# A change to a kernel

A Trainium2 kernel in raw Bass. Each change is traced through the code before it is run; then its result is given, and at the end why.

## The inputs

The reference program's inputs, by name, type and shape:

~~~text
L0_attn_x: float32 [4, 1024, 128]
L0_attn_W_in: float32 [256, 128]
L0_attn_W_state: float32 [128, 128]
L0_attn_W_dt: float32 [128, 128]
L0_attn_b_dt: float32 [128]
L0_attn_A_log: float32 [128]
L0_attn_W_C: float32 [128, 128]
L0_attn_D: float32 [128]
L0_attn_W_out: float32 [128, 128]
L0_ffn_gate_w: float32 [128, 8]
L0_ffn_gate_b: float32 [8]
L0_ffn_w1: float32 [8, 128, 512]
L0_ffn_b1: float32 [8, 512]
L0_ffn_w2: float32 [8, 512, 128]
L0_ffn_b2: float32 [8, 128]
L0_ffn_ln_g: float32 [128]
L0_ffn_ln_b: float32 [128]
L1_attn_xw: float32 [128]
L1_attn_rW: float32 [128, 128]
L1_attn_kW: float32 [128, 128]
L1_attn_vW: float32 [128, 128]
L1_attn_gW: float32 [128, 128]
L1_attn_r_la: float32 [64, 128]
L1_attn_r_lb: float32 [128, 64]
L1_attn_r_ll: float32 [128]
L1_attn_k_la: float32 [64, 128]
L1_attn_k_lb: float32 [128, 64]
L1_attn_k_ll: float32 [128]
L1_attn_v_la: float32 [64, 128]
L1_attn_v_lb: float32 [128, 64]
L1_attn_v_ll: float32 [128]
L1_attn_g_la: float32 [64, 128]
L1_attn_g_lb: float32 [128, 64]
L1_attn_g_ll: float32 [128]
L1_attn_d_la: float32 [64, 128]
L1_attn_d_lb: float32 [128, 64]
L1_attn_d_ll: float32 [128]
L1_attn_ln_w: float32 [8]
L1_attn_ln_b: float32 [8]
L1_attn_oW: float32 [128, 128]
L1_attn_init_state: float32 [16, 8, 8]
L1_attn_u: float32 [128]
L1_ffn_wg: float32 [8, 128]
L1_ffn_w1: float32 [8, 256, 128]
L1_ffn_w3: float32 [8, 256, 128]
L1_ffn_w2: float32 [8, 128, 256]
~~~

## The kernel

This version passes the check below. Parts that the changes do not touch are left out, as marked.

~~~python
from contextlib import ExitStack
import concourse.bass as bass
from concourse import mybir
F32 = mybir.dt.float32
F32R = mybir.dt.float32r
I32 = mybir.dt.int32
AX = mybir.AxisListType
ALU = mybir.AluOpType
ACT = mybir.ActivationFunctionType
P = 128
D = 128
NB, SEQ = 4, 1024
TOK = NB * SEQ
TILE = 512
SUB = TILE // P
NT = TOK // TILE
PAIRS = NT // 2
# ... lines 18 to 23 stand in the diff
TEMP = 0.9
# ... lines 25 to 27 left out
TOP = 2
GROUPS = TOK // P
PART_GROUPS = (8, 16, 8)
PARTS = len(PART_GROUPS)
MOST = max(PART_GROUPS)
GROUP0 = [sum(PART_GROUPS[:p]) for p in range(PARTS + 1)]
BODY = 4
UNROLL = 2
PART_TILES = [(g * P * TOP + E * (P - 1)) // P for g in PART_GROUPS]
PART_TILES[-1] += -sum(PART_TILES) % BODY
TILE0 = [sum(PART_TILES[:p]) for p in range(PARTS + 1)]
NTILES = TILE0[PARTS]
LO_ROW = 32
# ... lines 41 to 50 left out
LA = {"r": (0, 0), "k": (0, 1), "v": (1, 0), "g": (1, 1), "d": (2, 0)}
class Steps:
    def __init__(self, eng, sem, before, held=None):
        self.eng, self.sem, self.before, self.held, self.n = eng, sem, before, held, 0
    def step(self, ins):
        ins.then_inc(self.sem, 1)
        self.n += 1
    def settle(self):
        self.eng.wait_ge(self.sem, self.before + self.n)
    def settle_apart(self):
        self.settle()
        self.eng.sem_inc(self.held, 1)
class Layer:
# ... lines 64 to 66 left out
    def sb(self, name, shape, dt=F32):
        return self.ctx.enter_context(self.nc.sbuf_tensor(f"{self.name}_{name}", shape, dt))
    def bank(self, name):
        return self.ctx.enter_context(self.nc.psum_tensor(f"{self.name}_{name}", [P, TILE], F32))
    def sem(self, name):
        self.sems.append(self.nc.alloc_semaphore(name=f"{self.name}_{name}"))
        return self.sems[-1]
# ... lines 74 to 78 left out
def of_tile(x, t):
    return x[:, bass.ds(t * SUB, SUB), :]
def of_group(x, t, s):
    return x[:, bass.ds(t * SUB + s, 1), :].rearrange("p a d -> p (a d)")
# ... lines 83 to 91 stand in the diff
        raw_cols = raw_la[LORA:LORA + COLS, 2, :]
        banks = [L.bank(f"bank{k}") for k in range(8)]
# ... lines 94 to 106 stand in the diff
        squares = [(raw_sq[:, k, :], P, P) for k in range(len(SQUARES))]
        squares += [(raw_la[:, k, :] if k < 2 else raw_la[0:LORA + COLS, k, :], P if k < 2 else LORA + COLS, P) for k in range(3)]
        squares += [(raw_lb[:, k, :] if k < 2 else raw_lb[:, k, 0:LORA], P, P if k < 2 else LORA) for k in range(3)]
        outs = [res["sqT"][:, k, :] for k in range(len(SQUARES))]
# ... lines 111 to 118 stand in the diff
            def small(dst, src):
                sp.dma_start(dst, src).then_inc(small_in, 16)
# ... lines 121 to 128 stand in the diff
            small(res["before"][:, :], ins["const_before"])
            small(res["tile_start"][:, :], ins["const_tile_start"])
            small(res["gate_bias"][:, :], row(ins["L0_ffn_gate_b"]).broadcast_to([P, E]))
# ... lines 132 to 136 left out
            sp.wait_ge(ready, 1)
            sp.dma_start(slots_x.rearrange("(t p) d -> p t d", p=P), res["zeros"][:, :, :].broadcast_to([P, NTILES, D]))\
              .then_inc(later["slots_zeroed"], 16)
            for n, w in (("raw_s1", "L1_ffn_w1"), ("raw_s3", "L1_ffn_w3")):
                sp.dma_start(res[n][:, :, :], ins[w].rearrange("e (c p) h -> p (e c) h", p=P)).then_inc(later["swiglu_in"], 16)
            sp.dma_start(res["raw_s2"][:, :, :], ins["L1_ffn_w2"].rearrange("e h i -> h e i")).then_inc(later["swiglu_in"], 16)
            sp.wait_ge(x_in, 16)
        @block.gpsimd
        def _(pool):
            pool.memset(res["zeros"][:, :, :], 0.0)
            pool.memset(res["ones"][:, :], 1.0).then_inc(ready, 1)
            for n in VECTORS:
                pool.dma_start(raw_cols[COL[n]:COL[n] + 1, :], row(ins[n])).then_inc(vectors_in, 16)
            pool.dma_start(raw_cols[COL_WG:COL_WG + E, :], ins["L1_ffn_wg"]).then_inc(vectors_in, 16)
# ... lines 151 to 165 left out
            pool.tensor_tensor(res["head_centre"][:, :], ident[:, :], res["head_mean"][:, :], ALU.subtract).then_inc(misc, 1)
        @block.scalar
# ... lines 168 to 175 stand in the diff
                extra(raw_sq[:, 2 + k, :], ins[n])
            for q in LORAS:
                pair, half = LA[q]
# ... lines 179 to 187 stand in the diff
        @block.tensor
        def _(pe):
            pe.wait_ge(small_in, 16 * total_small)
            pe.wait_ge(vectors_in, 16 * (len(VECTORS) + 1))
            for k, (src, rows, cols) in enumerate(squares):
                if k >= 8:
                    pe.wait_ge(emptied, k - 7)
                pe.transpose(banks[k % 8][0:cols, 0:rows], src, ident[0:rows, 0:rows]).then_inc(turned, 1)
        @block.vector
        def _(dve):
# ... lines 198 to 213 stand in the diff
                                res["sqT"][:, SQ["vW"], :].rearrange("p (h j) -> p h j", j=HD)[:, :, j:j + 1]
                                .broadcast_to([P, HEADS, HD]))
def swiglu_weights(nc, res, ident, swiglu_in):
# ... lines 217 to 253 stand in the diff
        t1 = L.sb("t1", [P, 1])
        t2 = L.sb("t2", [P, 1])
        t3 = L.sb("t3", [P, 1])
# ... lines 257 to 261 left out
        def _(act):
# ... lines 263 to 266 left out
            act.activation(t3[:, :], t2[:, :], ACT.Ln, bias=1.0).then_inc(acted, 1)
# ... lines 268 to 270 left out
        def _(dve):
            dve.wait_ge(acted, 3)
# ... lines 273 to 279 stand in the diff
    QUADS = [g // SUB for g in PART_GROUPS]
# ... lines 281 to 289 stand in the diff
    base = res["e_temp"] if gelu else res["e_one"]
    with ExitStack() as ctx:
        L = Layer(nc, ctx, name)
# ... lines 293 to 296 left out
        G = object()
        lg, cut, first, mask, weight, gate = (each(n, G, E) for n in ("lg", "cut", "first", "mask", "weight", "gate"))
# ... lines 299 to 306 left out
        picked = each("picked", TOP, G, E)
# ... lines 308 to 333 stand in the diff
        var_ready, rstd_ready = L.sem("var_ready"), L.sem("rstd_ready")
        xn_ready = L.sem("xn_ready")
        xt_ps, xt_copied, xt_used = L.sem("xt_ps"), L.sem("xt_copied"), L.sem("xt_used")
        diff_ready, e2_ready = L.sem("diff_ready"), L.sem("e2_ready")
# ... lines 338 to 351 stand in the diff
        gates_ready = L.sem("gates_ready")
# ... lines 353 to 357 left out
        SENT = [16 * g * TOP for g in PART_GROUPS]
        group = lambda t, p: t[:, GROUP0[p]:GROUP0[p + 1]]
        def run(eng, body, beside, breaks=(), prepare=lambda i: None):
            i = 0
            while i < ITERS:
                n = i
                while n < ITERS - 1 and n > 0 and n not in beside and (n == i or n not in breaks):
# ... lines 365 to 410 stand in the diff
                n = QUAD0[p] + q
                pe.wait_ge(xn_ready, n + 1)
                if p == PARTS - 1:
# ... lines 414 to 417 left out
            def logits(p, q):
                n = QUAD0[p] + q
                pe.wait_ge(xt_copied, QUAD0[p + 1] if counts[p] is side else n + 1)
# ... lines 421 to 424 left out
            def count_tokens(p):
                pe.wait_ge(mask_ready, p + 1)
                chosen = mask[p][:, :, :].rearrange("p g e -> p (g e)")
                w = CW[p]
# ... lines 429 to 496 stand in the diff
                        turn_set(i * 2 + 2, 0, i + 1)
                    for part in beside.get(j, []):
# ... lines 499 to 510 stand in the diff
                    turn_tokens(p, q)
                    if q:
                        logits(p, q - 1)
# ... lines 514 to 519 stand in the diff
                           4: {0: at(logits, 2, 0) + at(logits, 2, 1), 3: at(count_tokens, 2)}},
# ... lines 521 to 541 stand in the diff
                for g in range(q * SUB, (q + 1) * SUB):
                    last = act.activation(back[p][0][:, g, :], back[p][0][:, g, :], ACT.Copy, scale=own[p][:, 0, g:g + 1])
                last.then_inc(lower_scaled, 1)
            def copy_tokens(p, q):
# ... lines 546 to 548 left out
                act.copy(xT[:, n % 2, :], early[p][q][:, :]).then_inc(xt_copied, 1)
            def body(i, first, last, beside, _ready):
# ... lines 551 to 578 stand in the diff
        def _(dve):
            ch = Steps(dve, chain, 0, held)
            def stats(p):
# ... lines 582 to 589 left out
                dve.tensor_scalar(group(ve, p), mv[:, GROUP0[p]:GROUP0[p + 1], 1], EPS, None, ALU.add).then_inc(var_ready, 1)
# ... lines 591 to 639 left out
            def places(p):
# ... lines 641 to 673 left out
                dve.tensor_scalar(index[p][:, :, :], place[p][:, :, :], -1.0, None, ALU.add).then_inc(index_ready, 1)
            def table(p):
# ... lines 676 to 680 left out
                tile_expert = expert[:, LAG + TILE0[p]:LAG + TILE0[p + 1]]
                ch.step(dve.tensor_reduce(tile_expert, ended[:, 0:tiles, :], AX.X, ALU.add))
# ... lines 683 to 688 stand in the diff
                for d in reversed(range(DIGITS - 1)):
                    to = packed[:, d % 2, lo:hi] if d else words[:, lo:hi]
                    ins = dve.scalar_tensor_tensor(to, so_far, float(E), digit(d), ALU.mult, ALU.add)
                    if d:
                        ch.step(ins)
                        ch.settle()
# ... lines 695 to 731 stand in the diff
                gs = range(q * SUB, (q + 1) * SUB)
# ... lines 733 to 740 left out
                if not gelu:
                    xt = x[:, GROUP0[p] + q * SUB:GROUP0[p] + (q + 1) * SUB, :]
                    dve.scalar_tensor_tensor(xt, y[0][:, wide, :], 0.5, xt, ALU.mult, ALU.add).then_inc(combined, 1)
            def norm(p, q):
# ... lines 745 to 757 left out
                dve.tensor_scalar(ve2[p][:, wide], mv2[p][:, wide, 1], EPS, None, ALU.add).then_inc(var2, 1)
            def finish(p, q):
# ... lines 760 to 769 left out
                ch.step(dve.tensor_tensor(y[0][:, wide, :], y[1][:, wide, :], res["post_g"][:, :].rearrange("p (a d) -> p a d", a=1)
                                          .broadcast_to([P, SUB, D]), ALU.mult))
                ch.settle()
                if q == 0:
# ... lines 774 to 787 stand in the diff
# ... lines 788 to 792 left out
# ... lines 793 to 799 stand in the diff
                            5: {2: at(places, 2), 3: at(table, 2)},
                            8: {1: at(gates, 0)},
                            9: {1: at(gates, 1)},
                            10: {1: at(gates, 2)},
                            13: {0: at(combine, 0, 0), 1: at(norm, 0, 0), 2: at(combine, 0, 1), 3: at(norm, 0, 1)},
                            14: {1: at(finish, 0, 0), 3: at(finish, 0, 1)},
# ... lines 806 to 813 stand in the diff
# ... lines 814 to 819 left out
        def _(pool):
# ... lines 821 to 826 left out
            def send(p):
                pool.wait_ge(index_ready, p + 1)
                for g in range(PART_GROUPS[p]):
                    for k in range(TOP):
                        pool.indirect_dma_start(slots_x[:, :], bass.IndirectOffsetOnAxis(index[p][:, k, g:g + 1], 0),
                                                xn[:, GROUP0[p] + g, :], None).then_inc(sent[p], 16)
# ... lines 833 to 836 left out
            def fetch(p, q):
                for g in range(q * SUB, (q + 1) * SUB):
                    for k in range(TOP):
                        pool.indirect_dma_start(back[p][k][:, g, :], None, slots_y[0:TILE0[p + 1] * P, :],
                                                bass.IndirectOffsetOnAxis(index[p][:, k, g:g + 1], 0)).then_inc(came[p][q], 16)
# ... lines 842 to 879 left out
def state_space(nc, x, res, ident):
# ... lines 881 to 883 left out
    with ExitStack() as ctx:
        L = Layer(nc, ctx, "ssm")
# ... lines 886 to 901 left out
        def _(pe):
# ... lines 903 to 927 left out
        def _(act):
# ... lines 929 to 950 left out
        def _(dve):
# ... lines 952 to 1014 left out
        def _(pool):
# ... lines 1016 to 1019 left out
def receptance(nc, x, res, ident, block_diag):
# ... lines 1021 to 1023 left out
    with ExitStack() as ctx:
        L = Layer(nc, ctx, "rwkv")
# ... lines 1026 to 1037 left out
        S = {}
# ... lines 1039 to 1050 left out
        def _(pe):
            with pe.Fori(0, STEPS_OF_TIME) as k:
# ... lines 1053 to 1065 left out
                def expand(n, p):
                    pair, half = LA[p]
# ... lines 1068 to 1125 left out
        def _(act):
# ... lines 1127 to 1172 left out
        def _(dve):
# ... lines 1174 to 1241 left out
                    dve.tensor_tensor(y[b], bank_b[b][:, :], v[b][:, :], ALU.add).then_inc(S["y_done"], 1)
# ... lines 1243 to 1258 left out
        def _(pool):
            with pool.Fori(0, STEPS_OF_TIME) as k:
# ... lines 1261 to 1263 left out
                for n, p in enumerate(LORAS):
                    for b in range(NB):
                        pool.wait_ge(S["scaled"], k * (NP * NB) + n * NB + b + 1)
                        pool.tensor_tensor(q[p][b][:, :], q[p][b][:, :], mid(b), ALU.add).then_inc(S["xin_ready"], 1)
                for j in range(HD):
                    n = k * (HD * NB) + j * NB
                    for b in range(NB):
# ... lines 1271 to 1273 left out
                        pool.tensor_tensor(T(b, 2), tw[b][:, j % 2, 0:TILE], q["r"][b][:, :], ALU.mult).then_inc(S["m_done"], 1)
def store(nc, x, out):
    with ExitStack() as ctx:
        stored = Layer(nc, ctx, "store").sem("stored")
        block = ctx.enter_context(nc.Block())
        @block.sync
        def _(sp):
            sp.dma_start(out.rearrange("b (g p) d -> p (b g) d", p=P), x[:, :, :]).then_inc(stored, 16)
            sp.wait_ge(stored, 16)
def build(nc, ins, out, layers=6):
    with ExitStack() as ctx:
        def sb(name, shape, dt=F32):
            return ctx.enter_context(nc.sbuf_tensor(name, shape, dt))
        x = sb("x", [P, NT * SUB, D])
        ident = sb("ident", [P, P])
        block_diag = sb("block_diag", [P, P])
        res = {}
        for n, shape in (("sqT", [P, len(SQUARES), P]), ("laT", [P, 3, P]), ("lbT", [P, 3, P]),
# ... lines 1292 to 1294 left out
                         ("gate0", [P, E]), ("before", [P, P]), ("ones", [P, P]), ("tile_start", [1, max(PART_TILES)]), ("zeros", [P, 1, D]),
# ... lines 1296 to 1322 stand in the diff
            if layers > 4:
                receptance(nc, x, res, ident, block_diag)
# ... lines 1325 to 1327 left out
_INS = ["L0_attn_x", "L0_attn_W_in", "L0_attn_W_state", "L0_attn_W_dt", "L0_attn_b_dt", "L0_attn_A_log", "L0_attn_W_C",
# ... lines 1329 to 1334 left out
def kernel(**inputs):
# ... lines 1336 to 1341 left out
    given = {n: _np.ascontiguousarray(inputs[n]) for n in _INS}
    given["const_ident"] = _np.eye(P, dtype=_np.float32)
# ... lines 1344 to 1349 stand in the diff
    out = nc.dram_tensor("out_x", (NB, SEQ, D), F32, kind="ExternalOutput").ap()
# ... lines 1351 to 1353 left out
~~~

## The check

Each version is built for the chip and then run in the instruction-level simulator with its race detector on. The run must end, and the outputs must be finite and agree with the reference within bounds. A version can fail by a data race, a semaphore race, a deadlock, NaN or inf, wrong values, a read of memory that it has not written, or a refusal by the build. The simulator fills memory that was never written with NaN and refuses most reads of bytes that still belong to an earlier tile.

## Change 1, to the kernel above

~~~diff
--- before.py
+++ after.py
@@ -18,6 +18,8 @@
 E = 8
 FF = 512
 FI = 256
+WIDE = FF + FF // P
+assert 2 * FI == FF
 HEADS, HD = 16, 8
 LORA = 64
 EPS = 1e-5
@@ -83,9 +85,7 @@
 def setup(nc, ins, x, res, ident, block_diag, slots_x, later):
     with ExitStack() as ctx:
         L = Layer(nc, ctx, "setup")
-        raw1 = L.sb("raw1", [P, E, FF])
-        raw2 = L.sb("raw2", [P, E * FF // P, D])
-        raw_bias = L.sb("raw_bias", [LO_ROW + 1, E * (FF + D)])
+        raw_bias = L.sb("raw_bias", [LO_ROW + 1, E * D])
         raw_sq = L.sb("raw_sq", [P, len(SQUARES), P])
         raw_la = L.sb("raw_la", [P, 3, P])
         raw_lb = L.sb("raw_lb", [P, 3, P])
@@ -94,13 +94,11 @@
         small_in = L.sem("small_in")
         vectors_in = L.sem("vectors_in")
         x_in = L.sem("x_in")
-        gelu_in = [L.sem("gelu_in1"), L.sem("gelu_in2")]
         bias_in = L.sem("bias_in")
         cleared = L.sem("cleared")
         ready = L.sem("ready")
         turned = L.sem("turned")
         emptied = L.sem("emptied")
-        high = L.sem("high")
         split = L.sem("split")
         misc = L.sem("misc")
         block = ctx.enter_context(nc.Block())
@@ -111,8 +109,6 @@
         outs += [res["laT"][:, k, :] if k < 2 else res["laT"][:, k, 0:LORA + COLS] for k in range(3)]
         outs += [res["lbT"][:, k, :] if k < 2 else res["lbT"][0:LORA, k, :] for k in range(3)]
         n_small = len(squares)
-        gelu_parts = [(raw1[:, :, :], res["w1h"][:, :, :], res["w1l"][:, :, :]),
-                      (raw2[:, :, :], res["w2"][:, :, 0, :], res["w2"][:, :, 1, :])]
         total_small = 8 + 2 + (len(SQUARES) - 1 + 2 * len(LORAS) + 1)
         @block.sync
         def _(sp):
@@ -121,8 +117,7 @@
             sp.dma_start(x[:, :, :], ins["L0_attn_x"].rearrange("b (g p) d -> p (b g) d", p=P)).then_inc(x_in, 16)
             sp.wait_ge(cleared, 1)
             for r in (0, LO_ROW):
-                sp.dma_start(raw_bias[r:r + 1, 0:E * FF], ins["L0_ffn_b1"].rearrange("(a e) f -> a (e f)", a=1)).then_inc(bias_in, 16)
-                sp.dma_start(raw_bias[r:r + 1, E * FF:], ins["L0_ffn_b2"].rearrange("(a e) f -> a (e f)", a=1)).then_inc(bias_in, 16)
+                sp.dma_start(raw_bias[r:r + 1, :], ins["L0_ffn_b2"].rearrange("(a e) f -> a (e f)", a=1)).then_inc(bias_in, 16)
             small(ident[:, :], ins["const_ident"])
             small(block_diag[:, :], ins["const_block"])
             small(res["gate0"][:, :], ins["L0_ffn_gate_w"])
@@ -168,8 +163,6 @@
         def _(act):
             def extra(dst, src):
                 act.dma_start(dst, src).then_inc(small_in, 16)
-            act.dma_start(raw1[:, :, :], ins["L0_ffn_w1"].rearrange("e d f -> d e f")).then_inc(gelu_in[0], 16)
-            act.dma_start(raw2[:, :, :], ins["L0_ffn_w2"].rearrange("e (c p) d -> p (e c) d", p=P)).then_inc(gelu_in[1], 16)
             extra(raw_sq[:, 0:2, :], ins["L0_attn_W_in"].rearrange("(a p) d -> p a d", p=P))
             for k, n in enumerate(("L0_attn_W_state", "L0_attn_W_dt", "L0_attn_W_C", "L0_attn_W_out", "L1_attn_rW",
                                    "L1_attn_kW", "L1_attn_vW", "L1_attn_gW", "L1_attn_oW")):
@@ -179,9 +172,9 @@
                 extra(raw_la[half * LORA:(half + 1) * LORA, pair, :], ins[f"L1_attn_{q}_la"])
                 extra(raw_lb[:, pair, half * LORA:(half + 1) * LORA], ins[f"L1_attn_{q}_lb"])
             extra(res["state0"][:, :], ins["L1_attn_init_state"].rearrange("h i j -> (h i) j"))
-            for k, (src, hi, _lo) in enumerate(gelu_parts):
-                act.wait_ge(gelu_in[k], 16)
-                act.copy(hi, src).then_inc(high, 1)
+            act.dma_start(res["w1"][:, :, 0:FF], ins["L0_ffn_w1"].rearrange("e d f -> d e f")).then_inc(later["gelu_in"], 16)
+            act.dma_start(res["w1"][:, :, FF:WIDE], ins["b1_columns"]).then_inc(later["gelu_in"], 16)
+            act.dma_start(res["w2"][:, :, :], ins["L0_ffn_w2"].rearrange("e (c p) d -> p (e c) d", p=P)).then_inc(later["gelu_in"], 16)
             for k, (dst, (src, rows, cols)) in enumerate(zip(outs, squares)):
                 act.wait_ge(turned, k + 1)
                 act.copy(dst, banks[k % 8][0:cols, 0:rows]).then_inc(emptied, 1)
@@ -198,16 +191,13 @@
             dve.memset(raw_bias[:, :], 0.0).then_inc(cleared, 1)
             dve.wait_ge(ready, 1)
             dve.tensor_copy(res["bias_ones"][:, :], res["ones"][0:LO_ROW + 1, :])
-            dve.wait_ge(bias_in, 64)
+            dve.wait_ge(bias_in, 32)
             lo = slice(LO_ROW, LO_ROW + 1)
             dve.tensor_copy(res["bias"][:, :], raw_bias[:, :]).then_inc(split, 1)
             dve.wait_ge(split, 1)
             dve.tensor_tensor(raw_bias[lo, :], raw_bias[lo, :], res["bias"][lo, :].bitcast(F32), ALU.subtract).then_inc(split, 1)
             dve.wait_ge(split, 2)
             dve.tensor_copy(res["bias"][lo, :], raw_bias[lo, :])
-            for k, (src, hi, lo) in enumerate(gelu_parts):
-                dve.wait_ge(high, k + 1)
-                dve.tensor_tensor(lo, src, hi.bitcast(F32), ALU.subtract)
             dve.wait_ge(emptied, n_small)
             for j in range(HD):
                 dve.tensor_copy(res["v_each"][:, j, :].rearrange("p (h i) -> p h i", i=HD),
@@ -217,37 +207,40 @@
     with ExitStack() as ctx:
         L = Layer(nc, ctx, "swiglu_weights")
         banks = [L.bank(f"bank{k}") for k in range(8)]
-        turned, emptied, high = L.sem("turned"), L.sem("emptied"), L.sem("high")
+        turned = L.sem("turned")
+        emptied = [L.sem("emptied_even"), L.sem("emptied_odd")]
         jobs = []
         for half, raw in enumerate(("raw_s1", "raw_s3")):
             for k in range(0, E * FI // P, 4):
                 e = slice(k * P // FI, (k + 4) * P // FI)
-                jobs.append(([res[raw][:, k + j, :] for j in range(4)], res["s13h"][:, e, half, :], res["s13l"][:, e, half, :]))
+                jobs.append(([res[raw][:, k + j, :] for j in range(4)], res["s13"][:, e, half * FI:(half + 1) * FI]))
         for k in range(0, E * FI // P, 4):
             jobs.append(([res["raw_s2"][:, (k + j) // 2, ((k + j) % 2) * P:((k + j) % 2 + 1) * P] for j in range(4)],
-                         res["s2"][:, k:k + 4, 0, :], res["s2"][:, k:k + 4, 1, :]))
+                         res["s2"][:, k:k + 4, :]))
         block = ctx.enter_context(nc.Block())
         def bank_as(k, like):
             return banks[k % 8][:, :].rearrange("p (c d) -> p c d", d=like.shape[-1])
         @block.tensor
         def _(pe):
             pe.wait_ge(swiglu_in, 48)
-            for k, (srcs, _hi, _lo) in enumerate(jobs):
+            for k, (srcs, _dst) in enumerate(jobs):
                 if k >= 8:
-                    pe.wait_ge(emptied, k - 7)
+                    pe.wait_ge(emptied[k % 2], (k - 8) // 2 + 1)
                 for j, src in enumerate(srcs):
                     last = pe.transpose(banks[k % 8][:, j * P:(j + 1) * P], src, ident[:, :])
                 last.then_inc(turned, 1)
         @block.scalar
         def _(act):
-            for k, (_src, hi, _lo) in enumerate(jobs):
+            for k in range(0, len(jobs), 2):
+                dst = jobs[k][1]
                 act.wait_ge(turned, k + 1)
-                act.copy(hi, bank_as(k, hi)).then_inc(high, 1)
+                act.copy(dst, bank_as(k, dst)).then_inc(emptied[0], 1)
         @block.vector
         def _(dve):
-            for k, (_src, hi, lo) in enumerate(jobs):
-                dve.wait_ge(high, k + 1)
-                dve.tensor_tensor(lo, bank_as(k, lo), hi.bitcast(F32), ALU.subtract).then_inc(emptied, 1)
+            for k in range(1, len(jobs), 2):
+                dst = jobs[k][1]
+                dve.wait_ge(turned, k + 1)
+                dve.tensor_copy(dst, bank_as(k, dst)).then_inc(emptied[1], 1)
 def rates(nc, res):
     with ExitStack() as ctx:
         L = Layer(nc, ctx, "rates")
@@ -273,7 +266,7 @@
             dve.scalar_tensor_tensor(t1[:, :], a_log, 0.0, t3[:, :], ALU.max, ALU.add).then_inc(summed, 1)
             dve.wait_ge(summed, 1)
             dve.tensor_scalar(res["neg_rate"][:, :], t1[:, :], RATE_EPS, -1.0, ALU.add, ALU.mult).then_inc(summed, 1)
-def mixture(nc, name, kind, x, res, ident, slots_x, slots_y, slots_zeroed=None):
+def mixture(nc, name, kind, x, res, ident, slots_x, slots_y, slots_zeroed=None, weights_in=None):
     gelu = kind == "gelu"
     F = FF if gelu else FI
     CH = F // P
@@ -281,9 +274,10 @@
     QUAD0 = [g // SUB for g in GROUP0]
     SET = BODY // 2
     ITERS = NTILES // BODY
-    TURN_LAG, LAG, RING = (1, 2, 2) if gelu else (2, 4, 4)
-    DIGITS = LAG + BODY
-    assert ITERS * BODY == NTILES and E ** DIGITS <= 2 ** 24
+    LAG, RING = (1, 2) if gelu else (2, 4)
+    BANKS = BODY
+    DIGITS = UNROLL * BODY
+    assert ITERS * BODY == NTILES and E ** DIGITS <= 2 ** 24 and LAG <= SET
     upto = lambda p: TILE0[p] // BODY
     ROUND = 1.5 * 2 ** 23
     gate_w = res["gate0"][:, :] if gelu else res["cols"][:, COL_WG:COL_WG + E]
@@ -308,26 +302,24 @@
         index = [L.sb(f"index{p}", [P, TOP, PART_GROUPS[p]], I32) for p in range(PARTS)]
         xT = L.sb("xT", [P, 2, TILE])
         ended = L.sb("ended", [1, max(PART_TILES), E])
-        expert = L.sb("expert", [1, LAG + NTILES])
+        expert = L.sb("expert", [1, LAG + NTILES + BODY])
+        expert_int = L.sb("expert_int", [1, NTILES], I32)
         packed = L.sb("packed", [1, 2, ITERS])
         words = L.sb("words", [1, ITERS], I32)
         xs = L.sb("xs", [P, BODY, D])
-        xTh = [L.sb(f"xTh{k}", [P, SET, P], F32R) for k in range(2)]
-        xTl = [L.sb(f"xTl{k}", [P, SET, P], F32R) for k in range(2)]
+        xsT = [L.sb(f"xsT{k}", [P, SET, P]) for k in range(2)]
+        weights = L.sb("weights", [P, BODY, WIDE if gelu else FF])
         hid = L.sb("hid", [P, RING, F])
-        sil = None if gelu else L.sb("sil", [P, 2, F])
-        hTh = L.sb("hTh", [P, RING, F], F32R)
-        hTl = L.sb("hTl", [P, RING, F], F32R)
+        sil = None if gelu else L.sb("sil", [P, BANKS, F])
         ys = [L.sb(f"ys{k}", [P, SET, D]) for k in range(2)]
         st2, mv2, ve2, rstd2 = each("st2", G, 6), each("mv2", G, 2), each("ve2", G), each("rstd2", G)
         back = [[xn[:, k * g:(k + 1) * g, :] for k in range(TOP)] for g in PART_GROUPS[:-1]]
         back.append([t[:, :, :].rearrange("p a b -> p (a b)").rearrange("p (g d) -> p g d", d=D) for t in (hid, xT)])
         turn = L.bank("turn")
-        hb = [L.bank(f"hb{k}") for k in range(2)]
-        tb = [L.bank(f"tb{k}") for k in range(2)]
+        hb = [L.bank(f"hb{k}") for k in range(BANKS)]
         ob = [L.bank(f"ob{k}") for k in range(2)]
         side = L.bank("side")
-        early = [hb, tb + [side, turn], [side, side]]
+        early = [hb[0:2], hb[2:4] + [side, turn], [side, side]]
         counts = [ob[0], ob[1], side]
         CW = [g * E for g in PART_GROUPS]
         chain, held = L.sem("dve_chain"), L.sem("held")
@@ -338,14 +330,13 @@
         mask_ready, counted = L.sem("mask_ready"), L.sem("counted")
         index_ready, table_ready = L.sem("index_ready"), L.sem("table_ready")
         sent = [L.sem(f"sent{p}") for p in range(PARTS)]
-        loaded = L.sem("loaded")
+        loaded = [L.sem(f"loaded{k}") for k in range(2)]
+        weights_ready = [L.sem(f"weights_ready{j}") for j in range(BODY)]
         turned = L.sem("turned")
-        xh_ready, split_done = L.sem("xh_ready"), L.sem("split_done")
+        set_ready = L.sem("set_ready")
         h_ready = L.sem("h_ready")
         sil_ready = L.sem("sil_ready")
         hid_ready = L.sem("hid_ready")
-        h_turned = L.sem("h_turned")
-        hh_ready, hl_ready = L.sem("hh_ready"), L.sem("hl_ready")
         out_ready, y_done = L.sem("out_ready"), L.sem("y_done")
         stored = [L.sem(f"stored{k}") for k in range(2)]
         came = [[L.sem(f"came{p}_{q}") for q in range(QUADS[p])] for p in range(PARTS)]
@@ -365,46 +356,72 @@
                     n += 1
                 if i in breaks:
                     breaks[i]()
-                times = (n - i) // UNROLL
-                if times > 1:
-                    with eng.Fori(0, times) as k:
-                        at = [k * UNROLL + (i + u) for u in range(UNROLL)]
-                        ready = [prepare(a) for a in at]
-                        for a, r in zip(at, ready):
-                            body(a, False, False, {}, r)
-                    i += times * UNROLL
+                turns = (n - i) // UNROLL
+                if turns > 1:
+                    with eng.Fori(0, turns) as k:
+                        ready = prepare(k * UNROLL + i)
+                        for u in range(UNROLL):
+                            body(k * UNROLL + (i + u), False, False, {}, (ready, u))
+                    i += turns * UNROLL
                 else:
-                    body(i, i == 0, i == ITERS - 1, beside.get(i, {}), prepare(i))
+                    body(i, i == 0, i == ITERS - 1, beside.get(i, {}), (prepare(i), 0))
                     i += 1
         @block.sync
         def _(sp):
-            BEHIND = LAG // SET
-            def load(i):
-                sp.dma_start(xs[:, :, :], slots_x[bass.ds(i * (BODY * P), BODY * P), :].rearrange("(j p) d -> p j d", p=P))\
-                  .then_inc(loaded, 16)
-            def store(k, odd, done):
-                sp.wait_ge(y_done, done)
+            SETS = NTILES // SET
+            w1 = res["w1" if gelu else "s13"]
+            def load(k, half):
+                sp.dma_start(xs[:, half * SET:(half + 1) * SET, :],
+                             slots_x[bass.ds(k * (SET * P), SET * P), :].rearrange("(j p) d -> p j d", p=P)).then_inc(loaded[half], 16)
+            def experts_of(i):
+                _, experts = nc.values_load_multi_w_load_instructions(
+                    expert_int[0:1, bass.ds(i * BODY, BODY)], engines=[mybir.EngineType.SP], min_val=0, max_val=E - 1)
+                return experts
+            def fill(j, e):
+                sp.dma_start(weights[:, j, :], w1[:, bass.ds(e, 1), :].rearrange("p a f -> p (a f)")).then_inc(weights_ready[j], 16)
+            def store(k, odd):
+                sp.wait_ge(y_done, k * SET + SET + 2)
                 sp.dma_start(slots_y[bass.ds(k * (SET * P), SET * P), :].rearrange("(j p) d -> p j d", p=P), ys[odd][:, :, :])\
                   .then_inc(stored[odd], 16)
-            def body(i):
-                sp.wait_ge(turned, i * 2 + 2)
-                load(i + 1)
-                for k in range(2):
-                    store(i * 2 + (k - BEHIND), (k - BEHIND) % 2, (i * 2 + (k - BEHIND + 1)) * SET + 2)
+            def body(i, first=False, load_odd=True, load_even=True, fills=True):
+                if load_odd:
+                    sp.wait_ge(turned, i * 2 + 2)
+                    load(i * 2 + 3, 1)
+                if fills:
+                    experts = experts_of(i + 1)
+                for j in range(BODY):
+                    if fills:
+                        sp.wait_ge(hid_ready, i * BODY + (j + 1 + BANKS))
+                        fill(j, experts[j])
+                    if j == 1 and not first:
+                        store(i * 2 - 1, 1)
+                    if j == 2 and load_even:
+                        sp.wait_ge(turned, i * 2 + 3)
+                        load(i * 2 + 4, 0)
+                store(i * 2, 0)
             sp.wait_ge(sent[0], SENT[0])
-            load(0)
-            sp.wait_ge(turned, 2)
-            load(1)
-            for k in range(2 - BEHIND):
-                store(k, k % 2, (k + 1) * SET + 2)
-            with sp.Fori(0, upto(1) - 2) as k:
-                body(k + 1)
-            for p in range(1, PARTS):
-                sp.wait_ge(sent[p], SENT[p])
-                with sp.Fori(0, upto(p + 1) - upto(p)) as k:
-                    body(k + (upto(p) - 1))
-            for k in range((ITERS - 1) * 2 - BEHIND, NTILES // SET):
-                store(k, k % 2, (k + 1) * SET + 2)
+            load(0, 0)
+            load(1, 1)
+            if weights_in:
+                sp.wait_ge(weights_in, 48)
+            sp.wait_ge(table_ready, 1)
+            for j, e in enumerate(experts_of(0)):
+                fill(j, e)
+            sp.wait_ge(turned, 1)
+            load(2, 0)
+            body(0, first=True)
+            i = 1
+            for p in range(1, PARTS + 1):
+                to = -(-(TILE0[p] - 2 * BODY - 1) // BODY) if p < PARTS else ITERS - 2
+                with sp.Fori(0, to - i) as k:
+                    body(k + i)
+                i = to
+                if p < PARTS:
+                    sp.wait_ge(sent[p], SENT[p])
+                    sp.wait_ge(table_ready, p + 1)
+            body(ITERS - 2, load_even=False)
+            body(ITERS - 1, load_odd=False, load_even=False, fills=False)
+            store(SETS - 1, 1)
         @block.tensor
         def _(pe):
             def turn_tokens(p, q):
@@ -429,68 +446,41 @@
                 pe.matmul(counts[p][:, w:2 * w], res["before"][:, :], chosen, start=True, stop=True)
                 pe.matmul(counts[p][:, 2 * w:3 * w], res["ones"][:, :], chosen, start=True, stop=True).then_inc(counted, 1)
             def turn_set(k, half, load):
-                pe.wait_ge(loaded, load * 16 + 16)
-                pe.wait_ge(split_done, k + 1)
+                pe.wait_ge(loaded[half], load * 16 + 16)
+                pe.wait_ge(set_ready, k + 1)
                 for j in range(SET):
                     last = pe.transpose(turn[:, j * P:(j + 1) * P], xs[:, half * SET + j, :], ident[:, :])
                 last.then_inc(turned, 1)
-            def first_products(s, j, k, e):
+            def first_products(s, j, i):
                 if j % SET == 0:
-                    pe.wait_ge(split_done, k + 2)
+                    pe.wait_ge(set_ready, i * 2 + (j // SET + 2))
+                pe.wait_ge(weights_ready[j], i * 16 + 16)
                 pe.wait_ge(hid_ready, s + 1)
-                xh, xl = (t[j // SET][:, j % SET, :] for t in (xTh, xTl))
-                o = hb[j % 2]
-                if gelu:
-                    flat = lambda w: w[:, bass.ds(e, 1), :].rearrange("p a f -> p (a f)")
-                    w1h, w1l = flat(res["w1h"]), flat(res["w1l"])
-                    pe.matmul(o[:, :], xh, w1h, start=True, stop=False)
-                    pe.matmul(o[:, :], xh, w1l, start=False, stop=False)
-                    pe.matmul(o[:, :], xl, w1h, start=False, stop=False)
-                    last = pe.matmul(o[:, :], res["bias_ones"][:, :], res["bias"][:, bass.ds(e * FF, FF)], start=False, stop=True)
-                else:
-                    wh, wl = (res[n][:, bass.ds(e, 1), :, :].rearrange("p a k f -> p (a k f)") for n in ("s13h", "s13l"))
-                    pe.matmul(o[:, :], xh, wh, start=True, stop=False)
-                    pe.matmul(o[:, :], xh, wl, start=False, stop=False)
-                    last = pe.matmul(o[:, :], xl, wh, start=False, stop=True)
+                for c in range(FF // P):
+                    last = pe.matmul(hb[j][:, c * P:(c + 1) * P], weights[:, j, c * P:(c + 1) * P], xsT[j // SET][:, j % SET, :],
+                                     start=True, stop=True)
                 last.then_inc(h_ready, 1)
-            def turn_hidden(s, j):
-                r, o = j % RING, tb[j % 2]
-                pe.wait_ge(hid_ready, s + 3)
-                pe.wait_ge(hl_ready, s + 1)
-                for c in range(CH):
-                    last = pe.transpose(o[:, c * P:(c + 1) * P], hid[:, r, c * P:(c + 1) * P], ident[:, :])
-                last.then_inc(h_turned, 1)
             def second_products(s, j, e):
-                pe.wait_ge(hl_ready, s + 3)
+                pe.wait_ge(hid_ready, s + (1 + BANKS))
                 pe.wait_ge(y_done, s + 1)
                 r, o = j % RING, ob[j % 2]
-                w2 = res["w2" if gelu else "s2"][:, :, :, :].rearrange("p (e c) h d -> p e c (h d)", e=E)
-                at = lambda c, n: w2[:, bass.ds(e, 1), c, 0:n].rearrange("p a d -> p (a d)")
-                cs = lambda c: slice(c * P, (c + 1) * P)
+                w2 = res["w2" if gelu else "s2"][:, :, :].rearrange("p (e c) d -> p e c d", e=E)
+                if gelu:
+                    pe.matmul(o[:, 0:D], res["bias_ones"][:, :], res["bias"][:, bass.ds(e * D, D)], start=True, stop=False)
                 for c in range(CH):
-                    if c:
-                        pe.matmul(o[:, D:2 * D], hTl[:, r, cs(c - 1)], at(c - 1, D),
-                                  start=False, stop=False)
-                    if c == CH - 1:
-                        pe.matmul(o[:, D:2 * D], hTl[:, r, cs(c)], at(c, D),
-                                  start=False, stop=False)
-                        if gelu:
-                            pe.matmul(o[:, 0:D], res["bias_ones"][:, :], res["bias"][:, bass.ds(e * D + E * FF, D)],
-                                      start=False, stop=False)
-                    last = pe.matmul(o[:, 0:2 * D], hTh[:, r, cs(c)], at(c, 2 * D),
-                                     start=c == 0, stop=c == CH - 1)
+                    last = pe.matmul(o[:, 0:D], hid[:, r, c * P:(c + 1) * P], w2[:, bass.ds(e, 1), c, :].rearrange("p a d -> p (a d)"),
+                                     start=not gelu and c == 0, stop=c == CH - 1)
                 last.then_inc(out_ready, 1)
             def word_of(i):
                 return pe.value_load(words[0:1, bass.ds(i, 1)], min_val=0, max_val=E ** DIGITS - 1)
-            def body(i, first, last, beside, word):
-                expert_of = lambda d: pe.snap((word >> (3 * d)) & (E - 1), min_val=0, max_val=E - 1)
+            def body(i, first, last, beside, ready):
+                word, u = ready
+                expert_of = lambda d: pe.snap((word >> (3 * (u * BODY + d))) & (E - 1), min_val=0, max_val=E - 1)
                 for j in range(BODY):
                     s = i * BODY + j
                     if j == 0:
                         turn_set(i * 2 + 1, 1, i)
-                    first_products(s, j, i * 2 + j // SET, expert_of(j + LAG))
-                    if not (first and j < TURN_LAG):
-                        turn_hidden(s - TURN_LAG, j - TURN_LAG)
+                    first_products(s, j, i)
                     if not (first and j < LAG):
                         second_products(s - LAG, j - LAG, expert_of(j))
                     if j == 2 and not last:
@@ -499,12 +489,9 @@
                         part()
                 if last:
                     for d in range(LAG):
-                        if d < TURN_LAG:
-                            turn_hidden(NTILES - TURN_LAG + d, BODY - TURN_LAG + d)
                         second_products(NTILES - LAG + d, BODY - LAG + d, expert_of(BODY + d))
             pe.sem_inc(xt_used, 2)
             pe.sem_inc(h_ready, 2 * SET)
-            pe.sem_inc(h_turned, RING)
             pe.sem_inc(out_ready, RING)
             for p in range(PARTS - 1):
                 for q in range(QUADS[p]):
@@ -514,6 +501,8 @@
                 logits(p, QUADS[p] - 1)
                 count_tokens(p)
             pe.wait_ge(table_ready, 1)
+            if weights_in:
+                pe.wait_ge(weights_in, 48)
             turn_set(0, 0, 0)
             at = lambda f, *a: [lambda: f(*a)]
             run(pe, body, {3: {2: at(turn_tokens, 2, 0), 3: at(turn_tokens, 2, 1)},
@@ -521,21 +510,20 @@
                 {upto(p): (lambda p=p: pe.wait_ge(table_ready, p + 1)) for p in range(1, PARTS)}, word_of)
         @block.scalar
         def _(act):
-            def high_tokens(k, half):
+            def copy_set(k, half):
                 act.wait_ge(turned, k + 1)
                 act.wait_ge(h_ready, k * SET + SET)
-                act.copy(xTh[half][:, :, :], turn[:, 0:SET * P].rearrange("p (j d) -> p j d", j=SET)).then_inc(xh_ready, 1)
+                act.copy(xsT[half][:, :, :], turn[:, 0:SET * P].rearrange("p (j d) -> p j d", j=SET)).then_inc(set_ready, 1)
             def nonlinear(s, j):
                 act.wait_ge(h_ready, s + 1 + 2 * SET)
                 if gelu:
-                    act.wait_ge(h_turned, s + 1)
-                    act.activation(hid[:, j % RING, :], hb[j % 2][:, :], ACT.Gelu).then_inc(hid_ready, 1)
+                    act.wait_ge(out_ready, s + 1)
+                    for c in range(CH):
+                        last = act.activation(hid[:, j % RING, c * P:(c + 1) * P], hb[j][:, c * P:(c + 1) * P], ACT.Gelu,
+                                              bias=weights[:, j, FF + c:FF + c + 1])
+                    last.then_inc(hid_ready, 1)
                 else:
-                    act.activation(sil[:, j % 2, :], hb[j % 2][:, 0:FI], ACT.Silu).then_inc(sil_ready, 1)
-            def high_hidden(s, j):
-                act.wait_ge(h_turned, s + 1 + RING)
-                act.wait_ge(out_ready, s + 1)
-                act.copy(hTh[:, j % RING, :], tb[j % 2][:, 0:F]).then_inc(hh_ready, 1)
+                    act.activation(sil[:, j, :], hb[j][:, 0:FI], ACT.Silu).then_inc(sil_ready, 1)
             def scale_lower(p, q):
                 act.wait_ge(gates_ready, p + 1)
                 act.wait_ge(came[p][q], 16 * SUB * TOP)
@@ -551,28 +539,24 @@
                 for j in range(BODY):
                     s = i * BODY + j
                     if j == 0:
-                        high_tokens(i * 2 + 1, 1)
+                        copy_set(i * 2 + 1, 1)
                     nonlinear(s, j)
-                    if not (first and j < TURN_LAG):
-                        high_hidden(s - TURN_LAG, j - TURN_LAG)
                     if j == 2 and not last:
-                        high_tokens(i * 2 + 2, 0)
+                        copy_set(i * 2 + 2, 0)
                     for part in beside.get(j, []):
                         part()
+            act.sem_inc(set_ready, 1)
             if gelu:
-                act.sem_inc(hid_ready, 2)
+                act.sem_inc(hid_ready, BANKS)
             for p in range(PARTS - 1):
                 for q in range(QUADS[p]):
                     copy_tokens(p, q)
             nc.scalar.preload_act_table(ACT.Gelu if gelu else ACT.Silu)
-            high_tokens(0, 0)
+            copy_set(0, 0)
             at = lambda f, *a: [lambda: f(*a)]
             run(act, body, {3: {2: at(copy_tokens, 2, 0), 3: at(copy_tokens, 2, 1)},
                             12: {3: at(scale_lower, 0, 0)}, 13: {1: at(scale_lower, 0, 1)},
                             19: {3: at(scale_lower, 1, 0)}, 20: {1: at(scale_lower, 1, 1)}})
-            for d in range(LAG):
-                if d < TURN_LAG:
-                    high_hidden(NTILES - TURN_LAG + d, BODY - TURN_LAG + d)
             for p, q in ((1, 2), (1, 3), (2, 0), (2, 1)):
                 scale_lower(p, q)
         @block.vector
@@ -683,6 +667,7 @@
                 ch.settle()
                 ch.step(dve.tensor_scalar(tile_expert, tile_expert, float(E - 1), None, ALU.min))
                 ch.settle()
+                ch.step(dve.tensor_copy(expert_int[:, TILE0[p]:TILE0[p + 1]], tile_expert))
                 lo, hi = upto(p), upto(p + 1)
                 digit = lambda d: expert[:, lo * BODY + d:(hi - 1) * BODY + d + 1:BODY]
                 so_far = digit(DIGITS - 1)
@@ -695,37 +680,22 @@
                     else:
                         ins.then_inc(table_ready, 1)
                     so_far = to
-            def low_tokens(k, half):
-                dve.wait_ge(xh_ready, k + 1)
-                dve.tensor_tensor(xTl[half][:, :, :], turn[:, 0:SET * P].rearrange("p (j d) -> p j d", j=SET),
-                                  xTh[half][:, :, :].bitcast(F32), ALU.subtract).then_inc(split_done, 1)
             def multiply(s, j):
                 dve.wait_ge(sil_ready, s + 1)
-                dve.wait_ge(h_turned, s + 1)
-                dve.tensor_tensor(hid[:, j % RING, :], sil[:, j % 2, :], hb[j % 2][:, FI:2 * FI], ALU.mult).then_inc(hid_ready, 1)
-            def low_hidden(s, j):
-                r = j % RING
-                dve.wait_ge(hh_ready, s + 1)
-                dve.tensor_tensor(hTl[:, r, :], tb[j % 2][:, 0:F], hTh[:, r, :].bitcast(F32), ALU.subtract).then_inc(hl_ready, 1)
+                dve.wait_ge(out_ready, s + 1)
+                dve.tensor_tensor(hid[:, j % RING, :], sil[:, j, :], hb[j][:, FI:2 * FI], ALU.mult).then_inc(hid_ready, 1)
             def output(s, j, kk):
                 dve.wait_ge(out_ready, s + 1 + RING)
                 if j % SET == 0:
                     dve.wait_ge(stored[j // SET], kk * 16 + 16)
-                dve.tensor_reduce(ys[j // SET][:, j % SET, :], ob[j % 2][:, 0:2 * D].rearrange("p (a d) -> p d a", a=2), AX.X, ALU.add)\
-                   .then_inc(y_done, 1)
+                dve.tensor_copy(ys[j // SET][:, j % SET, :], ob[j % 2][:, 0:D]).then_inc(y_done, 1)
             def body(i, first, last, beside, _ready):
                 for j in range(BODY):
                     s = i * BODY + j
-                    if j == 0:
-                        low_tokens(i * 2 + 1, 1)
                     if not gelu:
                         multiply(s, j)
-                    if not (first and j < TURN_LAG):
-                        low_hidden(s - TURN_LAG, j - TURN_LAG)
                     if not (first and j < LAG):
                         output(s - LAG, (j - LAG) % BODY, i if j >= LAG else i - 1)
-                    if j == 2 and not last:
-                        low_tokens(i * 2 + 2, 0)
                     for part in beside.get(j, []):
                         part()
             def combine(p, q):
@@ -774,14 +744,12 @@
                     dve.wait_ge(shifted, p + 1)
                 xt = x[:, GROUP0[p] + q * SUB:GROUP0[p] + (q + 1) * SUB, :]
                 dve.tensor_tensor(xt, xt, y[0][:, wide, :], ALU.add).then_inc(combined, 1)
-            dve.sem_inc(split_done, 1)
-            dve.sem_inc(hl_ready, 2)
             dve.sem_inc(y_done, 2)
             for k in range(2):
                 dve.sem_inc(stored[k], 16)
             if not gelu:
-                dve.sem_inc(hid_ready, 2)
-            dve.memset(expert[:, 0:LAG], 0.0)
+                dve.sem_inc(hid_ready, BANKS)
+            dve.memset(expert[:, :], 0.0)
             stats(0)
             normalise(0)
             stats(1)
@@ -793,7 +761,6 @@
             route(1)
             places(1)
             table(1)
-            low_tokens(0, 0)
             at = lambda f, *a: [lambda: f(*a)]
             run(dve, body, {3: {0: at(normalise, 2)},
                             4: {2: at(route, 2)},
@@ -806,8 +773,6 @@
                             20: {0: at(combine, 1, 0), 1: at(norm, 1, 0), 2: at(combine, 1, 1), 3: at(norm, 1, 1)},
                             21: {1: at(finish, 1, 0), 3: at(finish, 1, 1)}})
             for d in range(LAG):
-                if d < TURN_LAG:
-                    low_hidden(NTILES - TURN_LAG + d, BODY - TURN_LAG + d)
                 output(NTILES - LAG + d, BODY - LAG + d, ITERS - 1)
             quads = [(1, 2), (1, 3), (2, 0), (2, 1)]
             for n, (p, q) in enumerate(quads):
@@ -1296,27 +1261,26 @@
                          ("post_g", [P, D]), ("post_b", [P, D])):
             res[n] = sb(n, shape)
         res["cols"] = res["laT"][:, 2, LORA:LORA + COLS]
-        later = {n: nc.alloc_semaphore(name=n) for n in ("slots_zeroed", "swiglu_in")}
+        later = {n: nc.alloc_semaphore(name=n) for n in ("slots_zeroed", "swiglu_in", "gelu_in")}
         slots_x = nc.dram_tensor("slots_x", (NTILES * P, D), F32).ap()
         slots_y = nc.dram_tensor("slots_y", (NTILES * P, D), F32).ap()
         with ExitStack() as raw:
             for n, shape in (("raw_s1", [P, E * FI // P, D]), ("raw_s3", [P, E * FI // P, D]), ("raw_s2", [P, E, FI])):
                 res[n] = raw.enter_context(nc.sbuf_tensor(n, shape, F32))
             with ExitStack() as first:
-                for n, shape in (("w1h", [P, E, FF]), ("w1l", [P, E, FF]), ("w2", [P, E * FF // P, 2, D]),
-                                 ("bias", [LO_ROW + 1, E * (FF + D)]), ("bias_ones", [LO_ROW + 1, P])):
-                    res[n] = first.enter_context(nc.sbuf_tensor(n, shape, F32R))
+                for n, shape, dt in (("w1", [P, E, WIDE], F32), ("w2", [P, E * FF // P, D], F32),
+                                     ("bias", [LO_ROW + 1, E * D], F32R), ("bias_ones", [LO_ROW + 1, P], F32R)):
+                    res[n] = first.enter_context(nc.sbuf_tensor(n, shape, dt))
                 setup(nc, ins, x, res, ident, block_diag, slots_x, later)
                 rates(nc, res)
                 if layers > 0:
-                    mixture(nc, "gelu0", "gelu", x, res, ident, slots_x, slots_y, later["slots_zeroed"])
+                    mixture(nc, "gelu0", "gelu", x, res, ident, slots_x, slots_y, later["slots_zeroed"], later["gelu_in"])
                 if layers > 1:
                     state_space(nc, x, res, ident)
                 if layers > 2:
                     mixture(nc, "gelu1", "gelu", x, res, ident, slots_x, slots_y)
-            for n in ("s13h", "s13l"):
-                res[n] = raw.enter_context(nc.sbuf_tensor(n, [P, E, 2, FI], F32R))
-            res["s2"] = raw.enter_context(nc.sbuf_tensor("s2", [P, E * FI // P, 2, D], F32R))
+            for n, shape in (("s13", [P, E, FF]), ("s2", [P, E * FI // P, D])):
+                res[n] = raw.enter_context(nc.sbuf_tensor(n, shape, F32))
             if layers > 3:
                 swiglu_weights(nc, res, ident, later["swiglu_in"])
                 mixture(nc, "swiglu0", "swiglu", x, res, ident, slots_x, slots_y)
@@ -1344,6 +1308,7 @@
     given["const_block"] = _np.kron(_np.eye(HEADS, dtype=_np.float32), _np.ones((HD, HD), _np.float32))
     given["const_before"] = _np.triu(_np.ones((P, P), _np.float32), 1)
     given["const_tile_start"] = (P * _np.arange(max(PART_TILES), dtype=_np.float32)).reshape(1, -1)
+    given["b1_columns"] = _np.ascontiguousarray(given.pop("L0_ffn_b1").reshape(E, FF // P, P).transpose(2, 0, 1))
     for n, a in given.items():
         arrays[f"in_{n}"] = a
         aps[n] = nc.dram_tensor(f"in_{n}", a.shape, _mybir.dt.from_np(a.dtype), kind="ExternalInput").ap()
~~~

### Trace

1. Hunks in order.
- Constants add WIDE = 512 + 4 = 516.
- Setup loses raw1, raw2, `high` and the hi/lo splits of w1 and w2. raw_bias and `bias` shrink to E*D, and `bias_in` is awaited at 32.
- ACT loads w1 (with b1 columns) and w2 straight into `res`, on `later["gelu_in"]`.
- swiglu_weights splits its jobs between ACT (even) and DVE (odd), with two `emptied` semaphores.
- mixture gets DIGITS = 8, four `hb` banks, a `weights` ring, `expert_int`, `xsT`, `loaded` ×2, `weights_ready` ×4 and `set_ready`. It drops `tb`, hTh/hTl, `split_done`, `hl_ready` and `h_turned`.
- `run` prepares once per pair; SP is rewritten; PE, ACT and DVE bodies follow; build allocates single-copy weights.

2. Numbers. PART_TILES: (2048+1016)//128 = 23, (4096+1016)//128 = 39, 23; the sum 85 is padded by 3, so the last is 26. TILE0 = [0,23,62,88], NTILES = 88, ITERS = 22, upto = 0, 5, 15, 22.

3. Setup. The bias loop issues two DMAs, so 32 matches. Three weight DMAs give 48 on `gelu_in`, awaited in full by SP (w1) and by PE (w2) in gelu0; gelu1 runs later on the same two queues. `b1_columns` is (P, E, 4), which matches `w1[:, :, FF:WIDE]`. Each new name is filled before use.

4. swiglu_weights. There are 4+4+4 = 12 jobs. Job 8 waits emptied[0] ≥ 1, which is job 0; job 9 waits emptied[1] ≥ 1, which is job 1; job 11 waits ≥ 2, which is job 3. Destinations: s13[:, 2 experts, 256] is 4×128 columns viewed with d=256, and s2 is [.,4,128]. These fit.

5. Space. w1 drops from 32 KiB to about 16.1, w2 from 32 to 16, bias from 20 to 4; `weights` adds about 8 and hTh/hTl go. The footprint falls. Banks: turn + 4 hb + 2 ob + side = 8.

6. Words. 8^8 = 2^24, so the largest word, 2^24−1, is exact in fp32. Word i holds tiles 4i−LAG to 4i+7−LAG. With LAG 2: i=4 reaches 21 < 23; i=14 reaches 61 < 62; i=21 reaches expert index 91 of 94, and the tail is zeroed by `dve.memset(expert[:, :], 0.0)`. `u * BODY + d` picks digits 4 to 7 for the second body of a pair, tiles 4(i+1)+d−LAG. Correct. `expert_int` is stepped and settled in the digit loop before `table_ready`.

7. SP bounds. For p=1, `to` = ceil(14/4) = 4: trip i=3 loads set 10 (tiles 20, 21) and reads experts 16 to 19, all in part 0. For p=2, `to` = ceil(53/4) = 14: i=13 loads set 30 (tiles 60, 61). Last: body(20) loads set 43, body(21) loads nothing, and stores 42 and 43 close the list. Every set is loaded and stored once.

8. The weight ring. fill(j) in body i waits hid_ready ≥ 4i+j+1+4. With the initial 4, that is tile 4i+j finished, so PE has read weights[:, j] and ACT has read its bias columns. first_products waits weights_ready[j] ≥ 16(i+1). Bank hb[j] is reused after hid_ready ≥ s+1, which is tile s−4 consumed. In swiglu the same wait protects sil[:, j]. Closed.

9. Removed blocks: what else did `split_done` and `hl_ready` order? Formerly DVE ran `low_tokens(0, 0)` after `table(1)`. PE's first_products(0) waited split_done ≥ 2, with one initial increment, and so came after table(1). Second products waited on `hl_ready`, also from DVE. Now `set_ready` comes from ACT, and in the gelu kind `hid_ready` comes from ACT too.

10. Question: does anything still hold PE behind DVE's part-1 routing? The counts live in `counts = [ob[0], ob[1], side]`. PE's prologue runs `count_tokens(1)`, writing ob[1] columns w..3w and incrementing `counted`. It waits mask_ready ≥ 2, so route(1) has produced its mask, but the counts are consumed afterwards, in places(1) (its body is left out; the printed ACT prologue takes no counts and GpSimd cannot read PSUM, so DVE is the reader). DVE's order ends `route(1)`, `places(1)`, `table(1)`, with table(0) ahead of them since `table_ready` counts upwards.

11. PE after count_tokens(1), gelu0, first body:
- `table_ready` ≥ 1: table(0) only.
- weights_in 48: setup DMAs.
- turn_set(0): loaded[0] ≥ 16 from SP after sent[0], part 0; set_ready ≥ 1 is the initial ACT increment.
- j=0 and j=1: set_ready ≥ 2 from ACT's copy_set(0), weights_ready from SP after table_ready 1.
- j=2: second_products(0) on ob[0]: y_done ≥ 1, satisfied. places(0) precedes table(0), so ob[0] is ordered.
- turn_set(2): loaded[0] ≥ 32 from SP after turned 1; set_ready from ACT.
- j=3: second_products(1) writes ob[1]. It waits hid_ready ≥ 1+5 = 6, that is ACT's tile 1 over the initial 4, and y_done ≥ 2.

12. Does `y_done` help? `dve.sem_inc(y_done, 2)` stands before `stats(0)`, so 2 is reached before any routing. Only tile 2 needs y_done 3, from output(0), which follows table(1). ACT's nonlinear waits out_ready ≥ s+1 against an initial RING = 2 from PE, which brings in no DVE work. SP waits y_done ≥ 4 only in store(0), after its fills in body 0. Pool's own order is partly left out, but sent[0] needs only index_ready 1 as printed.

13. So PE's write of ob[1][:, 0:128] for tile 1 has no ordering against DVE's reads of ob[1] count columns. With 16 groups w = 128, so the counts sit at columns 128 to 383: the bytes are disjoint from columns 0:128, but the bank and quadrants are the same. The Trainium skill's PSUM page says engines on one bank and quadrant collide even at disjoint columns. Columns 0:128 may hold part-1 logits, whose reader route(1) precedes mask_ready. Thus the fault is a bank conflict. In addition, the `start=True` bias matmul clears only written-bits there, which does no harm to finished counts.

14. Does swiglu share it? There hid_ready comes from DVE multiply after table(1), so it is ordered. Only the gelu kind is exposed, and it runs first.

15. Weighing. Indexing, fills, digits and banks close. What remains is PE's tile-1 output in ob[1] against places(1), which the removed DVE split used to order. A bank conflict is permitted, though whether it overlaps in time depends on the schedule and on unseen lines of places. The forecast is a race reported in gelu0, with a pass as the main alternative.

Verdict before the run: it fails with a data race (chance of passing: 27 in 100).

### Result

The version failed with a data race.

~~~text
PsumBankConflict: PSUM bank conflict (core 0): PE WRITE(gelu0_ob1) and the earlier DVE READ(gelu0_ob1) both use PSUM bank 6, partitions 0-31, and nothing orders them: the earlier instruction is DVE instruction #200 and engine PE is only synchronized with DVE instructions through #190.
Prior Instruction I-4143 : DVE TensorScalarPtr wait:S[gelu0_dve_chain]>=48 out=[dt.float32@gelu0_taken1_set:[[128, 128], [1, 128]]] in=[dt.float32@gelu0_ob1_set+128:[[512, 128], [1, 128]], 2945, dt.float32@gelu0_pos1_set:[[128, 128], [1, 128]]] op0=AluOpType.add reverse0=False op1=AluOpType.add reverse1=False apply_transpose=False is_tensor_scalar_addr=False is_scalar_tensor_tensor=True is_tensor_tensor_scan=False negate_second_output=False  update:S[gelu0_dve_chain]++1
Current Instruction I-1125 :  PE Matmult out=[dt.float32@gelu0_ob1_set:[[512, 128], [1, 128]]] in=[dt.float32r@bias_set:R[PE_tmp_1123][[1024, 33], [1, 128]], dt.float32r@bias_ones_set:[[128, 33], [1, 128]]] start_tensor_calc=True stop_tensor_calc=False tile_size=(64, 128) tile_position=(0, 0) 
~~~

## Trying a fix

Steps 11 to 13 found it: PE's bias matmul I-1125 writes gelu0_ob1 beside DVE's I-4143, instruction #200, while PE is synchronized only through #190. PE must pass places(1). Waiting for `table_ready` at 2, after table(1), supplies that for both later products and every part-1 count read.

~~~diff
--- before.py
+++ after.py
@@ -501,5 +501,5 @@
                 logits(p, QUADS[p] - 1)
                 count_tokens(p)
-            pe.wait_ge(table_ready, 1)
+            pe.wait_ge(table_ready, 2)
             if weights_in:
                 pe.wait_ge(weights_in, 48)
~~~

DVE raises `table_ready` to 2 at the end of table(1), after its reads of ob[1], so every body write by PE follows them. PE has issued count_tokens(1) before this wait, and the printed DVE prologue needs nothing from PE's body, so no cycle appears. Part 2 counts use side, which the products never write. The main risk is a second fault in the new weight ring or swiglu that the early stop hid. Chance of passing: 80 in 100.

The patched version passed the check.

The run confirms the wait as a cure in the simulator; the patched version was not run on a chip. The patch adds more order than needed: `turn_set(0, 0, 0)`, `turn_set(1, 1, 0)`, the first products of tiles 0 to 2 and `second_products(0)` in gelu now also wait for table(1). By the printed waits, one just before `second_products(1)` should be enough for this fault. That places(1) holds the reads rests on left-out lines.

## Why change 1 failed

Two engines that use one PSUM bank and quadrant must be ordered, even at disjoint columns; the message and the Trainium skill's PSUM page give the rule. The page reports PSUM_COLLISION and wrong reads on chip, so an overlap in time would do harm there. Before the change, `first_products` waited on `split_done`, which `low_tokens(0, 0)` raised after `table(1)`. Its replacement `set_ready` comes from ACT, and nothing else that PE waits on before tile 1's output follows `places(1)`.

The trace in hindsight. The trace's forecast was right. Steps 9, 12 and 13 decided it: the lost `split_done` order, `y_done` satisfied at 2, and ob[1] written at tile 1.

Step 11 is false for gelu in "j=2: second_products(0)" and "j=3: second_products(1)": LAG is 1, so they come at j = 1 and j = 2, the latter before `turn_set(2)`. Waits 6 and 2 recount correctly.

Step 6's numbers hold for swiglu, where LAG is 2, but it left out gelu, where LAG is 1. Gelu reaches 22 and 62, and 91 of 93; tile 62 is the first of the last part, but the break at 15 keeps a pair from starting at 14, so that digit goes unused.

Step 10 inferred the reader from left-out lines, and step 13's part-1 logits were a guess. The message settles the reading engine, columns and bank.

To carry over. When a change removes a wait or moves a ready signal from one engine to another, check each PSUM bank and quadrant shared with earlier work of the old engine, and find a remaining wait, direct or through other engines, that orders that engine's last read or write there before the new access, disjoint columns included.
